# A change to a kernel

A Trainium2 kernel in raw Bass. Each change is traced through the code before it is run; then its result is given, and at the end why.

## The inputs

From the reference program:

~~~python
kernel_name = 'mk_gnn_resnorm_d1_gnn_r8_b42399'
_drawn_inputs = setup_inputs
def setup_inputs(seed: int=0):
    np.random.seed(seed)
    _w = jnp.asarray
    def _rec_inputs():
        import jax
        import jax.numpy as jnp
        _gk = jax.random.key(seed)
        x = -0.000202 + 1 * jax.random.normal(jax.random.fold_in(_gk, 1), (12500, 128), jnp.float32)
        _s = jax.random.randint(jax.random.fold_in(_gk, 2), (200000,), 0, 12500, jnp.int32)
        _d = jax.random.randint(jax.random.fold_in(_gk, 3), (200000,), 0, 12500, jnp.int32)
        _loop = jnp.arange(12500, dtype=jnp.int32)
        src = jnp.concatenate([_s, _d, _loop])
        dst = jnp.concatenate([_d, _s, _loop])
        _o = jnp.argsort(dst, stable=True)
        src = src[_o]
        dst = dst[_o]
        return (x, src, dst)
    x, src, dst = _rec_inputs()
    def _L0_gnn_setup():
        import jax, jax.numpy as jnp
        import numpy as np
        N_NODES = 6250
        N_EDGES = 100000
        IN_FEAT = 128
        OUT_FEAT = 128
        key = jax.random.key(seed)
        ks = jax.random.split(key, 9)
        s = 1.0 / np.sqrt(IN_FEAT)
        return {'x': jax.random.normal(ks[0], (N_NODES, IN_FEAT), dtype=jnp.float32), 'src': jax.random.randint(ks[1], (N_EDGES,), 0, N_NODES), 'dst': jax.random.randint(ks[2], (N_EDGES,), 0, N_NODES), 'W1': jax.random.uniform(ks[3], (IN_FEAT, OUT_FEAT), jnp.float32, -s, s), 'b1': jax.random.uniform(ks[4], (OUT_FEAT,), jnp.float32, -s, s), 'W2': jax.random.uniform(ks[5], (OUT_FEAT, 1), jnp.float32, -s, s), 'b2': jax.random.uniform(ks[6], (1,), jnp.float32, -s, s), 'W4': jax.random.uniform(ks[7], (IN_FEAT, OUT_FEAT), jnp.float32, -s, s), 'b4': jax.random.uniform(ks[8], (OUT_FEAT,), jnp.float32, -s, s)}
    _L0_gnn_all = _L0_gnn_setup()
    _L0_gnn_in = {k: v for k, v in _L0_gnn_all.items() if k in ('W1', 'b1', 'W2', 'b2', 'W4', 'b4')}
    del _L0_gnn_all
    return {'x': x, 'src': src, 'dst': dst, 'L0_gnn_W1': _L0_gnn_in['W1'], 'L0_gnn_b1': _L0_gnn_in['b1'], 'L0_gnn_W2': _L0_gnn_in['W2'], 'L0_gnn_b2': _L0_gnn_in['b2'], 'L0_gnn_W4': _L0_gnn_in['W4'], 'L0_gnn_b4': _L0_gnn_in['b4']}
def setup_inputs(seed=0):
    import zlib
    import numpy as np
    out = dict(_drawn_inputs(seed))
    spreads = {}
    factors = {'L0_gnn_b1': 26.638}
    for name, (base, spread) in spreads.items():
        noise = np.random.default_rng([zlib.crc32(name.encode()), seed]).standard_normal(out[name].shape)
        drawn = base * np.exp(spread * noise) if base else spread * noise
        out[name] = jnp.asarray(drawn.astype(out[name].dtype))
    for name, factor in factors.items():
        out[name] = (out[name] * factor).astype(out[name].dtype)
    return out
~~~

## The kernel

This version passes the check below. Parts that the changes do not touch are left out, as marked.

~~~python
import concourse.bass as bass
from concourse import mybir
from contextlib import ExitStack
FP32 = mybir.dt.float32
BF16 = mybir.dt.bfloat16
I32 = mybir.dt.int32
ALU = mybir.AluOpType
ACT = mybir.ActivationFunctionType
AX = mybir.AxisListType
# ... lines 10 to 27 stand in the diff
EARLY = 3
FULL = CHUNK + 102
PART = CHUNK - BATCH + 76
# ... lines 31 to 33 left out
HELD_ROW = 96
ROWS_AT = HELD - 5
# ... lines 36 to 39 left out
GT = 4
COLS = 8
BANKS = 2
PIECES = 4
HALVES = 2
# ... lines 45 to 47 left out
class Sizes:
    def __init__(self, nodes, edges):
# ... lines 50 to 53 left out
        self.chunks = len(self.starts) - 1
        self.batches = self.chunks * NB
# ... lines 56 to 63 left out
        self.row = {c: HELD_ROW + h for h, c in enumerate(self.held_chunks)}
        self.row.update({c: n for n, c in enumerate(others)})
        self.rows = HELD_ROW + HELD
        self.tiles = self.rows * K
        self.last_base = nodes - P
# ... lines 69 to 74 left out
        self.held = [c * NB for c in self.held_chunks]
# ... lines 76 to 80 left out
    def length(c):
        return BATCH + PART if Sizes.is_held(c) else FULL
class Chain:
    def __init__(self, eng, sem, before):
        self.eng, self.sem, self.count = eng, sem, before
    def __call__(self, ins):
        ins.then_inc(self.sem, 1)
        self.count = self.count + 1
        self.eng.wait_ge(self.sem, self.count)
def wait(eng, sem, value):
    if value > 0:
        eng.wait_ge(sem, value)
def build(nc, x, src, dst, W1, b1, W2, b2, W4, b4, x_cols, x_turned, held_src, src_rows, dst_rows_in, firsts, out):
    z = Sizes(x.shape[0], src.shape[0])
    with ExitStack() as ctx:
        def sb(name, shape, dt=FP32):
            return ctx.enter_context(nc.sbuf_tensor(name, shape, dt))
        def ps(name, shape, dt=FP32):
            return ctx.enter_context(nc.psum_tensor(name, shape, dt))
        def sem(name):
            return ctx.enter_context(nc.semaphore(name))
        def sems(name, n):
            return [sem(f"{name}{i}") for i in range(n)]
# ... lines 104 to 111 stand in the diff
        b1_col = sb("b1_col", [P, 1])
        b1_rows = sb("b1_rows", [P, F])
        b2_col = sb("b2_col", [P, 1])
        b4_rows = sb("b4_rows", [P, F])
        ones_col = sb("ones_col", [P, 1])
# ... lines 117 to 132 stand in the diff
        first_i = sb("first_i", [P, z.chunks], I32)
        row_base = sb("row_base", [P, 1])
        row_first = sb("row_first", [P, 1])
        row_gap = sb("row_gap", [P, 1])
        row_end = sb("row_end", [P, 1])
        row_cap = sb("row_cap", [P, 1])
# ... lines 139 to 152 stand in the diff
        held_x = sb("held_x", [P, HELD * BT, F])
# ... lines 154 to 162 stand in the diff
        logit = sb("logit", [P, 2, BT])
        scaled_x = edge_rows[:, SB * BT * P:].rearrange("p (s t f) -> p s t f", s=SB, t=BT)
# ... lines 165 to 173 stand in the diff
        mix = sb("mix", [P, F])
        y = sb("y", [P, F])
        stats = sb("stats", [P, 6])
# ... lines 177 to 179 left out
        bits = sb("bits", [P, 1], I32)
# ... lines 181 to 185 left out
        flag = sb("flag", [P, 1], I32)
        taken = [0]
        def in_arena(n):
            lo = taken[0]
            taken[0] = lo + n
            assert taken[0] <= RB * BT * 2 * F
            return arena[:, lo:lo + n]
        loops_out = in_arena(FULL).bitcast(I32)
# ... lines 194 to 196 left out
        row_dst = slots_of_x[:, ROWS_AT * BT * F:ROWS_AT * BT * F + FULL + 1].bitcast(I32)
        row_src = slots_of_x[:, SRC_AT * BT * F:SRC_AT * BT * F + FULL].bitcast(I32)
        ends = edge_rows[:, 0:FULL]
        turn_rows = edge_rows[:, 0:CHUNK]
        work = lists[:, 0:FULL]
        held_field = diff[:, :, :].rearrange("p t f -> p (t f)").bitcast(I32)
        fields = turn_rows[:, 0:z.tiles].bitcast(I32)
        rel_lin = loops_out.bitcast(BF16)[:, 0:CHUNK]
# ... lines 205 to 229 left out
        ps_z = [ps_both[:, 2 * GT * n:2 * GT * (n + 1), :] for n in range(2)]
# ... lines 231 to 238 left out
        def ps_window(c):
            bank = ps_win if c == 1 else turns[(c + 1) % 2]
            return bank[:, 2 * F:4 * F]
# ... lines 242 to 245 left out
        ps_bit = ps_rows.bitcast(I32)
        assert -(-FULL // PIECES) <= 2 * GT * F and FULL // HALVES <= 4 * GT * F and FULL % HALVES == 0
        ps_turn = [ps_z[n // 2][:, n % 2 * GT:n % 2 * GT + GT, :].rearrange("p t f -> p (t f)") for n in range(4)]
        ps_rel = [ps_z[n][:, 0:GT, :].rearrange("p t f -> p (t f)") for n in range(2)]
        def ps_wgt(g):
            lo = (g % 2) * BT
            return ps_log[:, lo:lo + tiles_of(g)]
        const_in = sem("const_in")
        w_in = sem("w_in")
        iota_done = sem("iota_done")
        const_chain = sem("const_chain")
        const_done = sem("const_done")
        held_src_in = sems("held_src_in", 2)
        rows_in = sem("rows_in")
        first_in = sem("first_in")
        base_chain = sem("base_chain")
# ... lines 262 to 271 stand in the diff
        act_chain = sem("act_chain")
        turn_rows_ready = sem("turn_rows_ready")
        src_ready = sem("src_ready")
# ... lines 275 to 278 left out
        group_in = sems("group_in", COLS)
        turned = sem("turned")
        turn_copied = sem("turn_copied")
        table_out = sems("table_out", STAGES)
        window_in = sems("window_in", 3)
# ... lines 284 to 295 stand in the diff
        heldT_copied = sem("heldT_copied")
        held_u_ready = sem("held_u_ready")
        held_u_copied = sem("held_u_copied")
        x_copied = sem("x_copied")
        gathered = sems("gathered", RB)
        away_ready = sem("away_ready")
# ... lines 302 to 314 left out
        rows_done = sem("rows_done")
        norm_chain = sem("norm_chain")
        y_ready = sem("y_ready")
        y_out = sems("y_out", 2)
# ... lines 319 to 323 left out
        sp_gate = sem("sp_gate")
# ... lines 325 to 330 left out
        g_ids_in = sems("g_ids_in", GU)
        g_x_in = sems("g_x_in", GU)
        g_added = sems("g_added", GU)
        g_node_in = sems("g_node_in", GU)
        g_node_out = sems("g_node_out", GU)
# ... lines 336 to 343 left out
        last_chunk = z.chunks - 1
        all_batches = z.batches + 1
        first_tiles = RB * BT
        def chunk_of(g):
            return min(g // NB, last_chunk)
        def chunk_and_place(g):
# ... lines 350 to 358 stand in the diff
        def end_of(c):
            return all_batches if c == last_chunk else (c + 1) * NB
        def tiles_of(g):
            return z.tail_tiles if g == z.batches else BT
        held_no = {g: h for h, g in enumerate(z.held)}
        ringed = [g for g in range(all_batches) if g not in held_no]
        place = {g: n for n, g in enumerate(ringed)}
# ... lines 366 to 369 left out
        def held_step(g):
            for h, at in enumerate(z.held):
                n = g - (z.held[h - 1] + 1 if h else 0)
                if g < at:
# ... lines 374 to 381 left out
        R, W = z.rows, FULL
        held_rows = slice(HELD_ROW, HELD_ROW + HELD)
        def place_bases(dve):
            v = nc.vector
            link = Chain(dve, base_chain, 0)
            dve.wait_ge(first_in, 16)
            c = z.chunks
            link(v.tensor_scalar(base_i[:, :], first_i[:, :], z.last_base, None, ALU.min))
            v.tensor_copy(base_f[:, :], base_i[:, :]).then_inc(base_ready, 1)
            dve.wait_ge(base_ready, 1)
            link(v.tensor_tensor(step[:, 1:c], base_f[:, 0:c - 1], base_f[:, 1:c], ALU.subtract))
        def place_rows(dve):
# ... lines 394 to 398 left out
            link(v.tensor_scalar(row_end[:, :], row_no[:, :], float(HELD_ROW), float(BATCH + PART - FULL),
                                 ALU.is_ge, ALU.mult))
            link(v.tensor_scalar(row_end[:, :], row_end[:, :], float(FULL), None, ALU.add))
            link(v.scalar_tensor_tensor(row_end[:, :], is_tail[:, :], float(z.left - FULL), row_end[:, :],
                                        ALU.mult, ALU.add))
            v.tensor_scalar(row_cap[:, :], is_tail[:, :], float(z.tail_tiles * P - CHUNK), float(CHUNK),
                            ALU.mult, ALU.add)
            link(v.tensor_scalar(row_last[:, :], is_tail[:, :], P - 1.0, None, ALU.add))
            dve.wait_ge(rows_in, 16 * 2)
            v.tensor_scalar(row_base[0:R, :], row_dst[0:R, 0:1], z.last_base, None, ALU.min)
            v.tensor_copy(row_first[0:HELD_ROW, :], row_dst[0:HELD_ROW, 0:1])
            v.tensor_copy(row_first[held_rows, :], row_dst[held_rows, BATCH:BATCH + 1])
            link(v.memset(loop_gaps[:, :], 0.0))
            for n in range(PIECES):
                lo, hi = n * W // PIECES, (n + 1) * W // PIECES
                place, differ = ps_place[0:R, 0:hi - lo], ps_differ[0:R, 0:hi - lo]
                link(v.tensor_scalar(place, row_dst[0:R, lo:hi], row_first[0:R, :], None, ALU.subtract))
                v.scalar_tensor_tensor(ends[0:R, lo:hi], row_dst[0:R, lo + 1:hi + 1], row_first[0:R, :], place,
                                       ALU.subtract, ALU.subtract)
                link(v.scalar_tensor_tensor(differ, row_src[0:R, lo:hi], row_first[0:R, :], place,
                                            ALU.subtract, ALU.not_equal))
                v.scalar_tensor_tensor(place, ends[0:R, lo:hi], 0.0, place, ALU.is_equal, ALU.mult)
                link(v.tensor_tensor(differ, ends[0:R, lo:hi], differ, ALU.mult))
                v.scalar_tensor_tensor(loops_out[0:R, lo:hi], row_src[0:R, lo:hi], float(FIELD), place,
                                       ALU.mult, ALU.add)
                link(v.tensor_reduce(loop_gaps[0:R, n:n + 1], differ, AX.X, ALU.max))
            v.tensor_reduce(extremes[0:R, 0:1], loop_gaps[0:R, :], AX.X, ALU.max)
            v.tensor_reduce(extremes[0:R, 1:2], ends[0:R, :], AX.X, ALU.max)
            v.tensor_reduce(extremes[0:R, 2:3], ends[0:R, :], AX.X, ALU.min)
            v.tensor_tensor(row_gap[0:R, :], row_first[0:R, :], row_base[0:R, :], ALU.subtract)
            v.tensor_tensor(extremes[0:R, 5:6], row_dst[0:R, W:W + 1], row_base[0:R, :], ALU.subtract)
            v.scalar_tensor_tensor(row_end[0:R, :], row_end[0:R, :], row_first[0:R, :], row_dst[0:R, W:W + 1],
# ... lines 431 to 438 stand in the diff
            link(v.tensor_scalar(none[0:R, :], none[0:R, :], row_gap[0:R, :], None, ALU.subtract))
            v.memset(loops_out[held_rows, 0:BATCH], 0).then_inc(rows_read, 1)
            dve.wait_ge(rows_read, 1)
            for bit in range(BITS):
                by = 1 << bit
                for n in range(HALVES):
                    lo, hi = n * W // HALVES, min((n + 1) * W // HALVES, W - by)
                    link(v.tensor_scalar(ps_bit[0:R, 0:hi - lo], loops_out[0:R, lo + by:hi + by], by, None,
                                         ALU.bitwise_and))
# ... lines 448 to 464 stand in the diff
            for n, lo in enumerate((0, P, CHUNK - P)):
                v.copy_predicated(loops_out[0:R, lo:lo + P], beyond[0:R, n, :], none[0:R, :])
                at = v.copy_predicated(work[0:R, lo:lo + P], beyond[0:R, n, :], none[0:R, :])
            at.then_inc(rows_closed, 1)
            dve.wait_ge(rows_closed, 1)
        TURNS = K // GT
        def take_lists(dve):
# ... lines 472 to 474 left out
            for n in range(TURNS):
                dve.wait_ge(lists_turned, n + 1)
                v.tensor_copy(to[:, n * GT:(n + 1) * GT, :],
                              ps_turn[n % 4][:, 0:GT * R].rearrange("p (t r) -> p t r", t=GT))\
                    .then_inc(lists_copied, 1)
            dve.wait_ge(lists_copied, TURNS)
# ... lines 481 to 492 stand in the diff
            s = k % COLS
            sp.dma_start(group_cols[:, s, :, :], x_turned[:, k * GT:(k + 1) * GT, :]).then_inc(group_in[s], 16)
        def copy_x(sp, k):
            each = z.nodes // z.groups
            sp.dma_start(table[k * each:(k + 1) * each, F:2 * F], x[k * each:(k + 1) * each, :]).then_inc(x_copied, 16)
        def project_group(pe, k):
            s, bank = k % COLS, ps_group[k % BANKS]
            pe.wait_ge(group_in[s], 16 * (k // COLS + 1))
            wait(pe, turn_copied, k - BANKS + 1)
            for t in range(GT):
                last = nc.tensor.matmul(bank[0:z.tp, t, :], group_cols[:, s, t, :], w14[:, 0:F],
                                        start=True, stop=True)
            last.then_inc(turned, 1)
        def copy_group(act, k):
            s = k % STAGES
            act.wait_ge(turned, k + 1)
            wait(act, table_out[s], 16 * (k // STAGES))
            act.sem_inc(act_gate, 1)
            nc.scalar.copy(group_u[0:z.tp, s, :, :], ps_group[k % BANKS][0:z.tp, :, :]).then_inc(turn_copied, 1)
            act.wait_ge(turn_copied, k + 1)
            act.dma_start(in_table(table, k)[:, :, 0:F], group_u[0:z.tp, s, :, :]).then_inc(table_out[s], 16)
        def turn_held(pe, h, q):
            pe.wait_ge(held_in, 16 * BT * HELD)
            wait(pe, held_u_copied, h * PAIRS + q)
            for t, e in enumerate(pair(q)):
                last = nc.tensor.transpose(ps_hid[:, t * P:(t + 1) * P], held_x[:, h * BT + e, :], ident[:, :])
            last.then_inc(heldT_ready, 1)
        def copy_heldT(act, h, q):
            n = len(pair(q))
            act.wait_ge(heldT_ready, h * PAIRS + q + 1)
            wait(act, held_u_ready, h * PAIRS + q)
            nc.scalar.copy(held_xT[:, 0:n, :], ps_hid[:, 0:n * P].rearrange("p (t e) -> p t e", e=P))\
                .then_inc(heldT_copied, 1)
        def project_held(pe, h, q):
            pe.wait_ge(heldT_copied, h * PAIRS + q + 1)
            for t, e in enumerate(pair(q)):
                last = nc.tensor.matmul(ps_hid[:, (2 + t) * P:(3 + t) * P], held_xT[:, t, :], w14[:, 0:F],
                                        start=True, stop=True)
            last.then_inc(held_u_ready, 1)
        def copy_held(act, h, q):
# ... lines 533 to 536 left out
            nc.scalar.copy(held_u[:, 2 * q:2 * q + n, :],
                           ps_hid[:, 2 * P:(2 + n) * P].rearrange("p (t f) -> p t f", f=F)).then_inc(held_u_copied, 1)
        def clamped(of, lo, hi, most):
# ... lines 540 to 567 stand in the diff
            sp.dma_start(window[:, c % 3, :], x[bass.ds(base, P), :]).then_inc(window_in[c % 3], 16)
        def store_result(sp, c):
            sp.wait_ge(y_ready, c + 1)
            if c:
                sp.wait_ge(y_out[(c - 1) % 2], 16 * ((c - 1) // 2 + 1))
            sp.sem_inc(sp_gate, 1)
            base = clamped(base_i, c, c + 1, z.last_base)[0]
            sp.dma_start(out[bass.ds(base, P), :], yout[:, c % 2, :]).then_inc(y_out[c % 2], 16)
        def windows_sync(sp):
# ... lines 577 to 579 left out
            sp.dma_start(first_i[:, :], firsts.rearrange("(a b) -> a b", a=1).to_broadcast([P, z.chunks]))\
# ... lines 581 to 585 left out
            sp.dma_start(row_src[0:z.rows, :], src_rows).then_inc(rows_in, 16)
            sp.dma_start(row_dst[0:z.rows, :], dst_rows_in).then_inc(rows_in, 16)
            for to, what in ((w2[:, :], W2),
                             (b1_rows[:, :], b1.rearrange("(a o) -> a o", a=1).to_broadcast([P, F])),
                             (b4_rows[:, :], b4.rearrange("(a o) -> a o", a=1).to_broadcast([P, F])),
                             (w2_rows[:, :], W2.rearrange("f a -> a f").to_broadcast([P, F])),
                             (b1_col[:, :], b1.rearrange("(p a) -> p a", a=1)),
                             (b2_col[:, :], b2.rearrange("(a o) -> a o", a=1).to_broadcast([P, 1]))):
                sp.dma_start(to, what).then_inc(const_in, 16)
            sp.wait_ge(base_ready, 1)
            sp.sem_inc(sp_gate, 1)
            for c in range(2):
                load_window(sp, c)
            for k in range(z.groups):
                copy_x(sp, k)
                if k + COLS < z.groups:
# ... lines 602 to 623 stand in the diff
            for q in range(2):
                sp.wait_ge(y_out[q], 16 * len(range(q, last_chunk + 1, 2)))
            sp.sem_inc(sp_gate, 1)
        def windows_gpsimd(pool):
            for h, g in enumerate(z.held):
                if h in (0, EARLY):
                    pool.wait_ge(held_src_in[h // EARLY], 16)
                    pool.sem_inc(pool_gate, 1)
                if h == SRC_AT:
                    pool.wait_ge(rows_read, 1)
                    pool.sem_inc(pool_gate, 1)
                if h in PACE:
                    pool.wait_ge(turned, PACE[h])
                    pool.sem_inc(pool_gate, 1)
                for t in range(BT):
                    ids = bass.IndirectOffsetOnAxis(ap=held_at[:, h * BT + t:h * BT + t + 1], axis=0)
# ... lines 640 to 644 left out
            pool.sem_inc(pool_gate, 1)
            for n, g in enumerate(ringed):
                if n >= RB:
                    pool.wait_ge(scaled, ringed[n - RB] + 1)
                    pool.sem_inc(pool_gate, 1)
                if n >= 2:
                    pool.wait_ge(z_ready, ringed[n - 2] + 1)
                for t in range(tiles_of(g)):
                    at = first_tile(g) + t
                    ids = bass.IndirectOffsetOnAxis(ap=src_at[:, at:at + 1], axis=0)
                    nc.gpsimd.indirect_dma_start(gath[:, slot_of(g) + t, :], None, table, ids)\
# ... lines 656 to 668 stand in the diff
                pe.wait_ge(sums_out, c)
                nc.tensor.matmul(ps_sums(c), carry_sel[:, c % 2, :], sums[:, :], start=False, stop=False)
            def add_up(g):
                b = g % SB
                c, j = chunk_and_place(g)
                stop = g + 1 == end_of(c)
# ... lines 675 to 677 left out
                for t in range(tiles_of(g)):
                    last = nc.tensor.matmul(ps_sums(c), hot_en[:, b, t, :], scaled_x[:, b, t, :],
                                            start=(j == 0 and t == 0), stop=(stop and t == tiles_of(g) - 1))
                last.then_inc(summed, 1)
            def project_window(c):
                pe.wait_ge(window_in[c % 3], 32 * (c // 3 + 1))
                wait(pe, win_read, c)
                wait(pe, sums_out, c - 2)
                nc.tensor.matmul(ps_window(c), winT[:, c % 2, :], w14[:, :], start=True, stop=True)\
                    .then_inc(win_ready, 1)
            def turn_lists():
                pe.wait_ge(turn_rows_ready, 1)
                for n in range(TURNS):
                    wait(pe, lists_copied, n - 3)
                    for t in range(GT):
                        at = (n * GT + t) * P
                        last = nc.tensor.transpose(ps_turn[n % 4][:, t * R:(t + 1) * R], turn_rows[0:R, at:at + P],
                                                   ident[0:R, 0:R])
                    last.then_inc(lists_turned, 1)
# ... lines 697 to 708 left out
            for g in range(all_batches):
# ... lines 710 to 712 left out
                if j == 2 and c + 2 <= last_chunk:
# ... lines 714 to 721 left out
                    if step_no == 2:
                        project_held(pe, h, q)
        def windows_scalar(act):
# ... lines 725 to 746 stand in the diff
                wait(act, summed, g + 1 - SB)
                act.wait_ge(logit_ready, g + 1)
                nc.scalar.activation(ps_wgt(g), logit[:, b, 0:n], ACT.Sigmoid, bias=b2_col[:, :])\
# ... lines 750 to 762 stand in the diff
                link = Chain(act, act_chain, 0)
                act.wait_ge(rows_closed, 1)
                link(nc.scalar.activation(turn_rows[0:R, :], loops_out[0:R, 0:CHUNK], ACT.Relu, bias=row_gap[0:R, :]))
                nc.scalar.copy(turn_rows[held_rows, 0:BATCH], held_field[held_rows, :]).then_inc(turn_rows_ready, 1)
                link(nc.scalar.activation(rel_lin[0:R, :], work[0:R, 0:CHUNK], ACT.Relu, bias=row_gap[0:R, :]))
                nc.scalar.copy(rel_lin[held_rows, 0:BATCH], held_field[held_rows, :]).then_inc(rel_lin_ready, 1)
            def copy_rel():
# ... lines 770 to 797 stand in the diff
                if g % DB == 0 and g + 3 + DB < all_batches:
                    load_dst_rows((g + 2) // DB + 2)
                if held_step(g):
# ... lines 801 to 805 left out
        def inverse_root(link):
            v = nc.vector
            link(v.tensor_scalar(var[:, :], mv[:, 1:2], EPS, None, ALU.add))
            v.tensor_scalar(neg_half[:, :], var[:, :], -0.5, None, ALU.mult)
            link(v.tensor_scalar(bits[:, :], var[:, :].bitcast(I32), 1, None, ALU.logical_shift_right))
            link(v.tensor_scalar(rstd[:, :].bitcast(I32), bits[:, :], -1.0, float(0x5F3759DF), ALU.mult, ALU.add))
            for _ in range(3):
                link(v.scalar_tensor_tensor(square[:, :], rstd[:, :], rstd[:, :], neg_half[:, :],
                                            ALU.mult, ALU.mult))
                link(v.scalar_tensor_tensor(rstd[:, :], square[:, :], 1.5, rstd[:, :], ALU.add, ALU.mult))
        ROWS, NORM = 4, 9
        def windows_vector(dve):
            v = nc.vector
            def difference(g):
# ... lines 820 to 827 left out
                v.tensor_tensor(ps_z[b][:, 0:n, :], ps_z[b][:, 0:n, :], u, ALU.subtract).then_inc(z_read, 1)
                dve.wait_ge(z_read, g + 1)
            def weigh(g):
                b, n = g % 2, tiles_of(g)
                wait(dve, logit_ready, g)
                v.scalar_tensor_tensor(diff[:, 0:n, :], ps_z[b][:, 0:n, :], 0.0,
                                       w2_rows[:, :].rearrange("p (a f) -> p a f", a=1).to_broadcast([P, n, F]),
                                       ALU.max, ALU.mult).then_inc(relu_ready, 1)
            def add_logit(g):
                b, n = g % 2, tiles_of(g)
                wait(dve, wgt_col_ready, g - 1)
                dve.wait_ge(relu_ready, g + 1)
                v.tensor_reduce(logit[:, b, 0:n], diff[:, 0:n, :], AX.X, ALU.add).then_inc(logit_ready, 1)
            def one_hot_rows(g):
                b, n, lo = g % SB, tiles_of(g), first_tile(g)
                wait(dve, summed, g + 1 - SB)
                v.tensor_tensor(hot_en[:, b, 0:n, :],
                                ps_col.rearrange("p (a n) -> p a n", a=1).to_broadcast([P, n, P]),
                                rel[:, lo:lo + n].rearrange("p (t a) -> p t a", a=1).to_broadcast([P, n, P]),
                                ALU.is_equal).then_inc(hot_en_ready, 1)
            def scale_rows(g):
                b, n = g % 2, tiles_of(g)
                rows = held_x[:, held_no[g] * BT:held_no[g] * BT + n, :] if g in held_no else \
                    gath[:, slot_of(g):slot_of(g) + n, F:2 * F]
                dve.wait_ge(wgt_ready, g + 1)
                v.tensor_tensor(scaled_x[:, g % SB, 0:n, 0:F], rows,
                                ps_wgt(g).rearrange("p (t a) -> p t a", a=1).to_broadcast([P, n, F]), ALU.mult)\
                    .then_inc(scaled, 1)
            def take_sums(c):
                dve.wait_ge(summed, end_of(c))
# ... lines 858 to 874 stand in the diff
            def finish_rows(c):
                link = Chain(dve, rows_chain, c * ROWS)
                dve.wait_ge(sums_out, c + 1)
                dve.wait_ge(win_read, c + 1)
                link(v.tensor_scalar(plus_one[:, :], sums[:, F:SW], 1.0, None, ALU.add))
                link(v.scalar_tensor_tensor(mix[:, :], window[:, c % 3, :], plus_one[:, 0:1],
                                            sums[:, 0:F], ALU.mult, ALU.subtract))
                v.scalar_tensor_tensor(y[:, :], lin[:, c % 3, :], plus_one[:, 1:2],
                                       mix[:, :], ALU.mult, ALU.add).then_inc(rows_done, 1)
                dve.wait_ge(rows_done, c + 1)
                link(v.bn_stats(stats[:, :], y[:, :]))
                dve.sem_inc(dve_gate, 1)
                link(v.bn_aggr(mv[:, :], stats[:, :]))
            def normalise(c):
                link = Chain(dve, norm_chain, c * NORM)
                inverse_root(link)
                dve.sem_inc(dve_gate, 1)
                wait(dve, y_out[c % 2], 16 * (c // 2))
                v.scalar_tensor_tensor(yout[:, c % 2, :], y[:, :], mv[:, 0:1], rstd[:, :].to_broadcast([P, F]),
                                       ALU.subtract, ALU.mult).then_inc(y_ready, 1)
            def judge():
                n = z.rows
# ... lines 897 to 916 stand in the diff
            place_rows(dve)
            judge()
# ... lines 919 to 936 stand in the diff
                    take_window(1)
                if j == 3 and c + 2 <= last_chunk:
                    take_window(c + 2)
# ... lines 940 to 947 stand in the diff
                    normalise(c - 1)
                if j == 2 and c < last_chunk:
                    select_carry(c + 1)
            take_sums(last_chunk)
            finish_rows(last_chunk)
            normalise(last_chunk)
        def constants_gpsimd(pool):
            nc.gpsimd.iota(col_minus_row[:, :], [[1, P]], base=0, channel_multiplier=-1,
                           allow_small_or_imprecise_dtypes=True).then_inc(iota_done, 1)
            nc.gpsimd.iota(row_no[:, :], [[0, 1]], base=0, channel_multiplier=1,
                           allow_small_or_imprecise_dtypes=True).then_inc(iota_done, 1)
# ... lines 959 to 971 stand in the diff
            dve.wait_ge(const_done, 1)
        def check_tensor(pe):
            pe.wait_ge(judged, 1)
            nc.tensor.matmul(ps_log[0:1, 0:1], bad[:, :], ones_col[:, :], start=True, stop=True)\
                .then_inc(total_ready, 1)
        def check_vector(dve):
            link = Chain(dve, flag_chain, 0)
# ... lines 979 to 990 left out
        def general_sync(sp):
# ... lines 992 to 1000 left out
            sp.sem_inc(g_tile, 1)
# ... lines 1002 to 1007 left out
            def node(n, i, u):
                sp.dma_start(g_acc[0:G, :], acc[bass.ds(n * G, G), :]).then_inc(g_node_in[u], 16)
                sp.dma_start(g_x[0:G, :], x[bass.ds(n * G, G), :]).then_inc(g_node_in[u], 16)
                sp.wait_ge(g_y_ready, n + 1)
                sp.dma_start(out[bass.ds(n * G, G), :], yout[0:G, 0, :]).then_inc(g_node_out[u], 16)
                sp.wait_ge(g_node_out[u], 16 * (i + 1))
                sp.sem_inc(sp_gate, 1)
# ... lines 1015 to 1017 left out
        def general_gpsimd(pool):
            def edge(t, i, u):
                pool.wait_ge(g_ids_in[u], 32 * (i + 1))
                pool.sem_inc(pool_gate, 1)
# ... lines 1022 to 1026 left out
                pool.sem_inc(pool_gate, 1)
# ... lines 1028 to 1031 left out
                pool.sem_inc(g_tile, 1)
# ... lines 1033 to 1059 left out
        def general_scalar(act):
            def edge(t, i, u):
                act.wait_ge(g_thetaT_ready, t + 1)
                nc.scalar.copy(g_thetaT[:, 0:G], ps_rel[1][:, 0:G]).then_inc(g_thetaT_copied, 1)
# ... lines 1064 to 1069 left out
            def node(n, i, u):
                act.wait_ge(g_xT_ready, n + 1)
                nc.scalar.copy(g_xT[:, 0:G], ps_rel[1][:, 0:G]).then_inc(g_xT_copied, 1)
            edge_tiles(act, edge)
            node_tiles(act, node)
        def general_vector(dve):
# ... lines 1076 to 1104 left out
            def node(n, i, u):
# ... lines 1106 to 1113 left out
                dve.sem_inc(dve_gate, 1)
                link(v.bn_aggr(mv[0:G, :], stats[0:G, :]))
                inverse_root(link)
                v.tensor_scalar(yout[0:G, 0, :], y[0:G, :], mv[0:G, 0:1], rstd[0:G, :],
                                ALU.subtract, ALU.mult).then_inc(g_y_ready, 1)
# ... lines 1119 to 1151 left out
def lay_out(inputs):
# ... lines 1153 to 1157 left out
    dst_rows = _np.zeros((z.rows, FULL + 1), dst.dtype)
    after = _np.append(dst, dst.dtype.type(z.nodes))
    at = {r: (z.starts[c], z.length(c)) for c, r in z.row.items()}
    at[z.tail_row] = (z.starts[-1], z.left)
    for r in range(z.rows):
        lo, n = at.get(r, at[0])
# ... lines 1164 to 1186 left out
~~~

## The check

Each version is built for the chip and then run in the instruction-level simulator with its race detector on. The run must end, and the outputs must be finite and agree with the reference within bounds. A version can fail by a data race, a semaphore race, a deadlock, NaN or inf, wrong values, a read of memory that it has not written, or a refusal by the build. The simulator fills memory that was never written with NaN and refuses most reads of bytes that still belong to an earlier tile.

## Change 1, to the kernel above

~~~diff
--- before.py
+++ after.py
@@ -10,18 +10,14 @@
 P = 128
 F = 128
 EPS = 1e-5
-ROUND = 12582912.0
 BT = 7
 NB = 4
 K = BT * NB
 CHUNK = K * P
 BATCH = BT * P
-NEAR = 42
-WK = 3 * NEAR
 SW = F + 2
 RB = 6
 SB = 3
-SLOTS = 4
 DB = 2
 HELD = 21
 EVERY = 5
@@ -104,8 +100,6 @@
         acc = nc.dram_tensor("acc", (z.nodes + P, F + 1), FP32, kind="Internal").ap()
         table = nc.dram_tensor("table", (z.nodes, 2 * F), FP32, kind="Internal").ap()
         rel_of = nc.dram_tensor("rel_of", (z.rows, CHUNK), BF16, kind="Internal").ap()
-        near_of = nc.dram_tensor("near_of", (z.rows, NB), FP32, kind="Internal").ap()
-        parts_of = nc.dram_tensor("parts_of", (SLOTS, 3 * P, F), BF16, kind="Internal").ap()
         w14 = sb("w14", [P, 2 * F])
         w2 = sb("w2", [P, 1])
         w2_rows = sb("w2_rows", [P, F])
@@ -117,16 +111,12 @@
         ident = sb("ident", [P, P])
         col_minus_row = sb("col_minus_row", [P, P])
         row_no = sb("row_no", [P, 1])
-        part_no = sb("part_no", [P, 1])
-        node_no = sb("node_no", [P, 1])
+        minus_row = sb("minus_row", [P, 1])
         before = sb("before", [P, P])
         lists = sb("lists", [P, z.tiles + z.tiles // 2], I32)
         src_at = lists[:, 0:z.tiles]
         rel = lists[:, z.tiles:z.tiles + z.tiles // 2].bitcast(BF16)
         held_at = sb("held_at", [P, HELD * BT], I32)
-        near_all = sb("near_all", [P, z.rows * NB])
-        near_row = sb("near_row", [P, z.rows * NB], I32)
-        neg_ids = sb("neg_ids", [P, z.rows * NB])
         base_i = sb("base_i", [P, z.chunks], I32)
         base_f = sb("base_f", [P, z.chunks])
         step = sb("step", [P, z.chunks])
@@ -139,14 +129,11 @@
         row_last = sb("row_last", [P, 1])
         is_tail = sb("is_tail", [P, 1])
         end_at = sb("end_at", [P, 3])
-        near_lin = sb("near_lin", [P, NB])
-        last_lin = sb("last_lin", [P, NB])
-        held_ends = sb("held_ends", [P, 2])
         none = sb("none", [P, P], I32)
         beyond = sb("beyond", [P, 3, P], I32)
-        extremes = sb("extremes", [P, 10])
+        extremes = sb("extremes", [P, 8])
         loop_gaps = sb("loop_gaps", [P, PIECES])
-        wrong = sb("wrong", [P, 12])
+        wrong = sb("wrong", [P, 10])
         bad = sb("bad", [P, 1])
         arena = sb("arena", [P, RB * BT * 2 * F])
         gath = arena[:, :].rearrange("p (t f) -> p t f", f=2 * F)
@@ -154,9 +141,8 @@
         held_u = sb("held_u", [P, BT, F])
         held_xT = sb("held_xT", [P, 2, P])
         dst_rows = sb("dst_rows", [P, 2, DB * BATCH], BF16)
-        parts = sb("parts", [P, 2 * NB, F], BF16)
         away = sb("away", [P, 2, BATCH], BF16)
-        hot_ne = sb("hot_ne", [P, 2, BATCH], BF16)
+        hot_ne = sb("hot_ne", [P, 2, BATCH])
         edge_rows = sb("edge_rows", [P, SB * BT * (P + SW)])
         hot_en = edge_rows[:, 0:SB * BT * P].rearrange("p (s t n) -> p s t n", s=SB, t=BT)
         diff = sb("diff", [P, BT, F])
@@ -165,9 +151,7 @@
         window = sb("window", [P, 3, F])
         winT = sb("winT", [P, 2, P])
         lin = sb("lin", [P, 3, F])
-        own = sb("own", [P, F])
-        rest = sb("rest", [P, F])
-        stage = sb("stage", [P, 2, 3, F], BF16)
+        own = sb("own", [P, 2, F])
         carry_sel = sb("carry_sel", [P, 2, P])
         sums = sb("sums", [P, SW])
         plus_one = sb("plus_one", [P, 2])
@@ -262,10 +246,6 @@
         base_ready = sem("base_ready")
         rows_link = sem("rows_link")
         rows_read = sem("rows_read")
-        near_lin_ready = sem("near_lin_ready")
-        near_of_out = sem("near_of_out")
-        near_in = sem("near_in")
-        near_ready = sem("near_ready")
         rel_lin_ready = sem("rel_lin_ready")
         rel_of_out = sem("rel_of_out")
         rows_closed = sem("rows_closed")
@@ -284,12 +264,6 @@
         win_ready = sem("win_ready")
         own_ready = sem("own_ready")
         win_read = sem("win_read")
-        high_ready = sem("high_ready")
-        rest_ready = sem("rest_ready")
-        mid_ready = sem("mid_ready")
-        low_ready = sem("low_ready")
-        parts_out = sems("parts_out", 2)
-        parts_in = sems("parts_in", 2 * NB)
         rows_of_dst_in = sems("rows_of_dst_in", 2)
         held_in = sem("held_in")
         heldT_ready = sem("heldT_ready")
@@ -350,9 +324,6 @@
             return chunk_of(g), g - chunk_of(g) * NB
         def row_and_place(g):
             return (z.tail_row, 0) if g == z.batches else (z.row[g // NB], g % NB)
-        def near_no(g):
-            r, j = row_and_place(g)
-            return r * NB + j
         def first_tile(g):
             r, j = row_and_place(g)
             return r * K + j * BT
@@ -431,8 +402,6 @@
                                    ALU.add, ALU.subtract)
             link(v.tensor_scalar(held_field[held_rows, :], row_dst[held_rows, 0:BATCH], row_base[held_rows, :], None,
                                  ALU.subtract))
-            v.tensor_scalar(held_ends[held_rows, :], row_dst[held_rows, 0:2 * (BATCH - 1):BATCH - 1],
-                            row_base[held_rows, :], None, ALU.subtract)
             v.tensor_scalar(work[held_rows, 0:BATCH], ends[held_rows, 0:BATCH], float(NONE), None, ALU.mult)
             link(v.tensor_tensor(extremes[0:R, 3:4], row_end[0:R, :], row_cap[0:R, :], ALU.subtract))
             link(v.tensor_tensor(held_field[held_rows, :], held_field[held_rows, :], work[held_rows, 0:BATCH], ALU.max))
@@ -448,17 +417,8 @@
                     link(v.copy_predicated(loops_out[0:R, lo:hi], ps_bit[0:R, 0:hi - lo],
                                            loops_out[0:R, lo + by:hi + by]))
             link(v.tensor_scalar(work[0:R, 0:CHUNK], loops_out[0:R, 0:CHUNK], NONE, None, ALU.bitwise_and))
-            firsts_of = work[0:R, 0:CHUNK].rearrange("p (j e) -> p j e", e=BATCH)
-            v.tensor_scalar(last_lin[0:R, 0:NB - 1], firsts_of[:, 0:NB - 1, BATCH - 1], row_gap[0:R, :], None, ALU.add)
-            link(v.tensor_scalar(near_lin[0:R, :], firsts_of[:, :, 0], row_gap[0:R, :], 0.0, ALU.add, ALU.max))
-            link(v.tensor_scalar(near_lin[0:R, :], near_lin[0:R, :], float(P - NEAR), None, ALU.min))
-            v.tensor_copy(last_lin[held_rows, 0:1], held_ends[held_rows, 1:2])
-            v.tensor_scalar(near_lin[held_rows, 0:1], held_ends[held_rows, 0:1], 0.0, float(P - NEAR), ALU.max, ALU.min)\
-                .then_inc(near_lin_ready, 1)
-            dve.wait_ge(near_lin_ready, 1)
             for n, at in enumerate((0, P, CHUNK - P)):
                 v.tensor_scalar(end_at[0:R, n:n + 1], row_end[0:R, :], float(at), None, ALU.subtract)
-            link(v.tensor_copy(last_lin[0:R, NB - 1:NB], extremes[0:R, 5:6]))
             for n in range(3):
                 at = v.tensor_scalar(beyond[0:R, n, :], ps_col[0:R, :], end_at[0:R, n:n + 1], None, ALU.is_ge)
             link(at)
@@ -481,12 +441,6 @@
             link = Chain(dve, lists_chain, 0)
             link(v.tensor_scalar(fields, src_at, NONE, None, ALU.bitwise_and))
             v.tensor_scalar(src_at, src_at, 8, None, ALU.logical_shift_right).then_inc(src_ready, 1)
-        def place_near(dve):
-            v = nc.vector
-            dve.wait_ge(near_in, 16)
-            v.tensor_scalar(near_row[:, :], near_all[:, :], 3.0, None, ALU.mult).then_inc(near_ready, 1)
-            v.tensor_scalar(neg_ids[:, :], near_all[:, :], node_no[:, :], -1.0, ALU.add, ALU.mult)\
-                .then_inc(near_ready, 1)
         def in_table(a, k):
             return a.rearrange("(p i) f -> p i f", i=z.each)[:, k * GT:(k + 1) * GT, :]
         def load_group(sp, k):
@@ -540,28 +494,6 @@
             return nc.values_load_multi_w_load_instructions(
                 of[0:1, lo:hi], engines=[mybir.EngineType.SP], min_val=0, max_val=most,
                 skip_runtime_bounds_check_because="place_bases clamps it to this range")[1]
-        def load_parts(sp, g, row):
-            buf = g % (2 * NB)
-            sp.dma_start(parts[0:WK, buf, :], parts_of[chunk_of(g) % SLOTS, bass.ds(row, WK), :])\
-                .then_inc(parts_in[buf], 16)
-        def store_parts(sp, c):
-            sp.wait_ge(low_ready, c + 1)
-            sp.sem_inc(sp_gate, 1)
-            sp.dma_start(parts_of[c % SLOTS, :, :].rearrange("(p m) f -> p m f", m=3), stage[:, c % 2, :, :])\
-                .then_inc(parts_out[c % 2], 16)
-            if 0 < c < last_chunk:
-                wait(sp, rows_done, c - 1)
-                sp.wait_ge(win_ready, c)
-                sp.sem_inc(sp_gate, 1)
-                load_window(sp, c + 1)
-            sp.wait_ge(parts_out[c % 2], 16 * (c // 2 + 1))
-            sp.sem_inc(sp_gate, 1)
-            lo, hi = c * NB, end_of(c)
-            rows = clamped(near_row, near_no(lo), near_no(lo) + NB, 3 * (P - NEAR))
-            if c == last_chunk:
-                rows = rows + clamped(near_row, near_no(z.batches), near_no(z.batches) + 1, 3 * (P - NEAR))
-            for g in range(lo, hi):
-                load_parts(sp, g, rows[g - lo])
         def load_window(sp, c):
             base = clamped(base_i, c, c + 1, z.last_base)[0]
             sp.dma_start(winT[:, c % 2, :], x_cols[:, bass.ds(base, P)]).then_inc(window_in[c % 3], 16)
@@ -602,22 +534,15 @@
                     sp.wait_ge(turned, k + 1)
                     sp.sem_inc(sp_gate, 1)
                     load_group(sp, k + COLS)
-            sp.wait_ge(near_lin_ready, 1)
-            sp.sem_inc(sp_gate, 1)
-            sp.dma_start(near_of, near_lin[0:z.rows, :]).then_inc(near_of_out, 16)
-            sp.wait_ge(near_of_out, 16)
-            sp.sem_inc(sp_gate, 1)
-            sp.dma_start(near_all[:, :], near_of.rearrange("(a r) j -> a (r j)", a=1).to_broadcast([P, z.rows * NB]))\
-                .then_inc(near_in, 16)
             sp.wait_ge(rel_lin_ready, 1)
             sp.sem_inc(sp_gate, 1)
             sp.dma_start(rel_of, rel_lin[0:z.rows, :]).then_inc(rel_of_out, 16)
-            sp.wait_ge(near_ready, 1)
-            sp.sem_inc(sp_gate, 1)
-            store_parts(sp, 0)
             for c in range(last_chunk + 1):
-                if c < last_chunk:
-                    store_parts(sp, c + 1)
+                if 0 < c < last_chunk:
+                    wait(sp, rows_done, c - 1)
+                    sp.wait_ge(win_ready, c)
+                    sp.sem_inc(sp_gate, 1)
+                    load_window(sp, c + 1)
                 if c:
                     store_result(sp, c - 1)
             store_result(sp, last_chunk)
@@ -656,13 +581,13 @@
                         .then_inc(gathered[place[g] % RB], 16)
         def windows_tensor(pe):
             def own_side(g):
-                b, buf = g % 2, g % (2 * NB)
+                b, c = g % 2, chunk_of(g)
                 wait(pe, relu_ready, g - 1)
-                pe.wait_ge(parts_in[buf], 16 * (g // (2 * NB) + 1))
+                pe.wait_ge(own_ready, c + 1)
                 pe.wait_ge(hot_ready, g + 1)
                 for t in range(tiles_of(g)):
-                    last = nc.tensor.matmul(ps_z[b][:, t, :], hot_ne[0:WK, b, t * P:(t + 1) * P],
-                                            parts[0:WK, buf, :], start=True, stop=True)
+                    last = nc.tensor.matmul(ps_z[b][:, t, :], hot_ne[:, b, t * P:(t + 1) * P], own[:, c % 2, :],
+                                            start=True, stop=True)
                 last.then_inc(z_ready, 1)
             def carry(c):
                 pe.wait_ge(carry_ready, c)
@@ -725,22 +650,22 @@
             def load_dst_rows(p):
                 r, j = row_and_place(p * DB)
                 n = sum(tiles_of(g) for g in range(p * DB, min(all_batches, (p + 1) * DB))) * P
-                nc.scalar.dma_start(dst_rows[0:WK, p % 2, 0:n],
-                                    rel_of[r:r + 1, j * BATCH:j * BATCH + n].to_broadcast([WK, n]))\
+                nc.scalar.dma_start(dst_rows[:, p % 2, 0:n],
+                                    rel_of[r:r + 1, j * BATCH:j * BATCH + n].to_broadcast([P, n]))\
                     .then_inc(rows_of_dst_in[p % 2], 16)
             def distance(g):
                 b, p, lo = g % 2, g // DB, g % DB * BATCH
                 n = tiles_of(g) * P
                 wait(act, hot_ready, g - 1)
                 act.wait_ge(rows_of_dst_in[p % 2], 16 * (p // 2 + 1))
-                nc.scalar.activation(away[0:WK, b, 0:n], dst_rows[0:WK, p % 2, lo:lo + n], ACT.Abs,
-                                     bias=neg_ids[0:WK, near_no(g):near_no(g) + 1]).then_inc(away_ready, 1)
+                nc.scalar.activation(away[:, b, 0:n], dst_rows[:, p % 2, lo:lo + n], ACT.Abs,
+                                     bias=minus_row[:, :]).then_inc(away_ready, 1)
             def one_hot(g):
                 b = g % 2
                 n = tiles_of(g) * P
                 wait(act, z_ready, g - 1)
                 act.wait_ge(away_ready, g + 1)
-                nc.scalar.activation(hot_ne[0:WK, b, 0:n], away[0:WK, b, 0:n], ACT.Relu, bias=ones_col[0:WK, :],
+                nc.scalar.activation(hot_ne[:, b, 0:n], away[:, b, 0:n], ACT.Relu, bias=ones_col[:, :],
                                      scale=-1.0).then_inc(hot_ready, 1)
             def gate(g):
                 b, n = g % 2, tiles_of(g)
@@ -750,13 +675,6 @@
                     .then_inc(wgt_ready, 1)
                 nc.scalar.activation(scaled_x[:, g % SB, 0:n, F], logit[:, b, 0:n], ACT.Sigmoid, bias=b2_col[:, :])\
                     .then_inc(wgt_col_ready, 1)
-            def high(c):
-                act.wait_ge(own_ready, c + 1)
-                wait(act, parts_out[c % 2], 16 * (c // 2))
-                nc.scalar.copy(stage[:, c % 2, 0, :], own[:, :]).then_inc(high_ready, 1)
-            def mid(c):
-                act.wait_ge(rest_ready, c + 1)
-                nc.scalar.copy(stage[:, c % 2, 1, :], rest[:, :]).then_inc(mid_ready, 1)
             for k in range(z.groups):
                 copy_group(act, k)
             def close_rows():
@@ -770,28 +688,19 @@
                 act.wait_ge(lists_chain, 1)
                 nc.scalar.copy(rel, fields).then_inc(lists_ready, 1)
             close_rows()
-            high(0)
             act.wait_ge(rel_of_out, 16)
             act.sem_inc(act_gate, 1)
             for p in range(2):
                 load_dst_rows(p)
             copy_rel()
-            mid(0)
             act.wait_ge(const_in, 16 * 6)
-            act.wait_ge(near_ready, 2)
             for g in range(3):
                 distance(g)
                 one_hot(g)
             load_dst_rows(2)
             for g in range(all_batches):
                 c, j = chunk_and_place(g)
-                if j == 1 and c < last_chunk:
-                    mid(c + 1)
                 gate(g)
-                if g == 0:
-                    high(1)
-                if j == 3 and c + 2 <= last_chunk:
-                    high(c + 2)
                 if g + 3 < all_batches:
                     distance(g + 3)
                     one_hot(g + 3)
@@ -858,17 +767,9 @@
                 v.tensor_copy(sums[:, :], ps_sums(c)).then_inc(sums_out, 1)
             def take_window(c):
                 dve.wait_ge(win_ready, c + 1)
-                wait(dve, low_ready, c)
-                v.tensor_tensor(own[:, :], ps_window(c)[:, 0:F], b1_rows[:, :], ALU.add).then_inc(own_ready, 1)
+                v.tensor_tensor(own[:, c % 2, :], ps_window(c)[:, 0:F], b1_rows[:, :], ALU.add).then_inc(own_ready, 1)
                 wait(dve, rows_done, c - 2)
                 v.tensor_tensor(lin[:, c % 3, :], ps_window(c)[:, F:2 * F], b4_rows[:, :], ALU.add).then_inc(win_read, 1)
-            def take_high(c):
-                dve.wait_ge(high_ready, c + 1)
-                v.tensor_tensor(rest[:, :], own[:, :], stage[:, c % 2, 0, :], ALU.subtract).then_inc(rest_ready, 1)
-            def low(c):
-                dve.wait_ge(mid_ready, c + 1)
-                v.tensor_tensor(stage[:, c % 2, 2, :], rest[:, :], stage[:, c % 2, 1, :], ALU.subtract)\
-                    .then_inc(low_ready, 1)
             def select_carry(c):
                 v.tensor_scalar(carry_sel[:, c % 2, :], col_minus_row[:, :], step[:, c:c + 1], None,
                                 ALU.is_equal).then_inc(carry_ready, 1)
@@ -897,20 +798,16 @@
                 link = Chain(dve, judge_chain, 0)
                 v.tensor_reduce(extremes[:, 6:7], step[:, 1:z.chunks], AX.X, ALU.max)
                 v.tensor_reduce(extremes[:, 7:8], step[:, 1:z.chunks], AX.X, ALU.min)
-                v.scalar_tensor_tensor(row_cap[0:n, :], is_tail[0:n, :], float(CHUNK), row_end[0:n, :],
-                                       ALU.mult, ALU.add)
+                link(v.scalar_tensor_tensor(row_cap[0:n, :], is_tail[0:n, :], float(CHUNK), row_end[0:n, :],
+                                            ALU.mult, ALU.add))
                 v.tensor_tensor(extremes[0:n, 5:6], extremes[0:n, 5:6], row_last[0:n, :], ALU.subtract)
-                link(v.scalar_tensor_tensor(last_lin[0:n, :], last_lin[0:n, :], P - 1.0, near_lin[0:n, :],
-                                            ALU.min, ALU.subtract))
-                v.tensor_reduce(extremes[0:n, 8:9], last_lin[0:n, :], AX.X, ALU.max)
-                v.tensor_reduce(extremes[0:n, 9:10], last_lin[0:n, :], AX.X, ALU.min)
                 link(v.tensor_scalar(extremes[0:n, 4:5], row_cap[0:n, :], CHUNK - P + 1.0, None, ALU.subtract))
-                for w, (e, most) in enumerate(((0, 0.0), (1, 1.0), (3, 0.0), (5, 0.0), (6, 0.0), (8, NEAR - 1.0))):
+                for w, (e, most) in enumerate(((0, 0.0), (1, 1.0), (3, 0.0), (5, 0.0), (6, 0.0))):
                     v.tensor_scalar(wrong[:, w:w + 1], extremes[:, e:e + 1], most, None, ALU.is_gt)
-                for w, (e, least) in enumerate(((2, 0.0), (4, 0.0), (7, -float(P)), (9, 0.0))):
-                    v.tensor_scalar(wrong[:, 6 + w:7 + w], extremes[:, e:e + 1], least, None, ALU.is_lt)
-                v.tensor_scalar(wrong[:, 10:11], base_f[:, 0:1], 0.0, None, ALU.not_equal)
-                link(v.tensor_scalar(wrong[:, 11:12], base_f[:, last_chunk:z.chunks], float(z.last_base), None,
+                for w, (e, least) in enumerate(((2, 0.0), (4, 0.0), (7, -float(P)))):
+                    v.tensor_scalar(wrong[:, 5 + w:6 + w], extremes[:, e:e + 1], least, None, ALU.is_lt)
+                v.tensor_scalar(wrong[:, 8:9], base_f[:, 0:1], 0.0, None, ALU.not_equal)
+                link(v.tensor_scalar(wrong[:, 9:10], base_f[:, last_chunk:z.chunks], float(z.last_base), None,
                                      ALU.not_equal))
                 v.tensor_reduce(bad[:, :], wrong[:, :], AX.X, ALU.add).then_inc(judged, 1)
             place_bases(dve)
@@ -919,18 +816,13 @@
             dve.wait_ge(const_in, 16 * 6)
             take_window(0)
             take_lists(dve)
-            take_high(0)
-            place_near(dve)
             dve.wait_ge(lists_ready, 1)
             v.memset(scaled_x[:, :, :, F + 1:SW], 1.0)
-            low(0)
             check_vector(dve)
             for g in range(all_batches):
                 c, j = chunk_and_place(g)
                 difference(g)
                 weigh(g)
-                if j == 1 and c < last_chunk:
-                    low(c + 1)
                 one_hot_rows(g)
                 add_logit(g)
                 if g == 0:
@@ -940,8 +832,6 @@
                 if j == 1 and c:
                     take_sums(c - 1)
                 scale_rows(g)
-                if j == 0 and c < last_chunk:
-                    take_high(c + 1)
                 if j == 1 and c:
                     finish_rows(c - 1)
                 if j == 2 and c:
@@ -959,13 +849,10 @@
         def constants_vector(dve):
             v = nc.vector
             dve.wait_ge(iota_done, 2)
-            link = Chain(dve, const_chain, 0)
             v.tensor_scalar(ident[:, :], col_minus_row[:, :], 0.0, None, ALU.is_equal)
             v.tensor_scalar(before[:, :], col_minus_row[:, :], 0.0, None, ALU.is_lt)
             v.tensor_scalar(ps_col, col_minus_row[:, :], row_no[:, :], None, ALU.add)
-            link(v.tensor_scalar(part_no[:, :], row_no[:, :], 1.0, 1.0 / 3.0, ALU.subtract, ALU.mult))
-            link(v.tensor_scalar(node_no[:, :], part_no[:, :], ROUND, None, ALU.add))
-            link(v.tensor_scalar(node_no[:, :], node_no[:, :], ROUND, None, ALU.subtract))
+            v.tensor_scalar(minus_row[:, :], row_no[:, :], -1.0, None, ALU.mult)
             v.memset(ones_col[:, :], 1.0)
             v.memset(hot_ne[:, :, :], 0.0)
             v.tensor_scalar(spare_row[:, :], row_no[:, :], float(z.nodes), None, ALU.add).then_inc(const_done, 1)
~~~

### Trace

1. Hunks in order.
- Constants `ROUND`, `NEAR`, `WK`, `SLOTS` go; DRAM `near_of`, `parts_of` go.
- SBUF: `part_no`, `node_no`, `near_*`, `neg_ids`, `last_lin`, `held_ends`, `parts`, `rest`, `stage` go. `minus_row` [P,1] comes. `extremes` is 8 wide, `wrong` 10. `hot_ne` becomes fp32. `own` becomes [P,2,F].
- Semaphores of the near and parts paths go.
- `place_rows` loses the `held_ends`, `near_lin` and `last_lin` instructions, with their links and the `near_lin_ready` wait.
- `place_near`, `load_parts`, `store_parts` go; `load_window` moves into the SP result loop.
- PE `own_side` reads `own[:, c % 2, :]` under `own_ready`.
- ACT `distance` and `one_hot` use all 128 partitions, `distance` with `minus_row`; `high` and `mid` go.
- DVE `take_window` writes `own[:, c % 2, :]`; `take_high` and `low` go; `judge` is re-indexed; `constants_vector` loses its chain.

2. Space. `hot_ne` grows from 3584 to 7168 bytes per partition. `parts` gives back 8 × 128 × 2 = 2048 bytes and `stage` 1536, and three arrays of `z.rows * NB` 4-byte words go, with rows = 96 + 21 = 117, so 5616 bytes. `own` at 1024 bytes equals the old `own` plus `rest`. SBUF use falls.

3. `own` reuse. Does `take_window(c + 2)` overwrite half c % 2 while PE still reads it? It runs at j == 3 of chunk c. `difference(g)` comes first in that iteration; its opening lines are left out, but it ends by updating `ps_z[b]` and incrementing `z_read`. A read of PE's result there needs `z_ready` at g + 1. For c = 0, g = 3, the matmuls of batches 0 to 3 are then finished, and batches 4 to 7 read half 1. At g = 0 `take_window(1)` fills half 1. PE waits `own_ready` >= c + 1: 1 for batches 0 to 3, 2 for batch 4. The last chunk's extra batch uses the same half, and no later window follows. The halves hold, subject to that unseen wait.

4. Operands. `hot_ne` and `own` are both fp32, as are `hot_en` and `scaled_x` in `add_up`. The product is [128 × 128] by 128 columns, 7 tiles into `ps_z`, each `start=True, stop=True`. The one-hot has a single 1 per edge, since the distance |dst − p| is a small integer, exact in bf16, and `Relu(1 − away)` is 1 only at zero distance. A marker of 255 gives zero in every row. Values look right.

5. `minus_row`: who writes it before ACT reads? DVE writes it after `iota_done` >= 2, before the instruction that increments `const_done`, and DVE waits for that. `rows_closed` is incremented later and ACT waits for it in `close_rows` before any `distance`. `ones_col` takes the same path. In `constants_vector` no remaining instruction reads another's output, so losing `const_chain` there costs nothing.

6. SP order. The load of window c + 1 now sits in iteration c, ahead of `store_result(c - 1)`. For c = 1: `win_ready` >= 1, then window 2 goes into `winT` half 0, which window 0 has left. For c = 2: `rows_done` >= 1 and `win_ready` >= 2, after `store_result(0)`, which needs `y_ready` 1 from `normalise(0)` at batch 6. PE projects window 3 around batch 6, and DVE needs `z_ready` 7 and sums through batch 3, among others, to reach that. Is there a cycle? None appears if batch 6's own side is issued ahead, and ACT running three batches ahead fits that; the PE loop's order is left out. Window 3 goes to `window` slot 0, last read by `finish_rows(0)`, covered by `rows_done` 1. The last trip, c = last_chunk − 1, loads last_chunk.

7. `judge`. The new link on `row_cap` orders it before `extremes[0:n, 4:5]` is formed. The 5:6 update and the 6 and 7 reductions precede a link before `wrong` reads them. `wrong` columns run 0 to 4, 5 to 7, 8, 9: ten, all written. This is sound.

8. `place_rows`, around the removed lines. What remains after the masking of `work` is: `v.tensor_scalar(end_at[0:R, n:n + 1], row_end[0:R, :], float(at), None, ALU.subtract)` for n = 0, 1, 2, then at once `at = v.tensor_scalar(beyond[0:R, n, :], ps_col[0:R, :], end_at[0:R, n:n + 1], None, ALU.is_ge)` for n = 0, 1, 2, then `link(at)`. Does anything wait between the writes of `end_at` and its reads as a pointer scalar? Before the change, `link(v.tensor_copy(last_lin[0:R, NB - 1:NB], extremes[0:R, 5:6]))` stood between. That link waited for an instruction after the three writes and so covered them. It is deleted, and none of the three writes carries an increment. The link on `work` comes earlier and covers none of them.

9. Does program order on DVE suffice? The Trainium skill's VectorE page ("VectorE: DVE Perf Modes") says the drain does not make a same-engine read after write safe, and a `[P,1]` result used as the next op's scalar is read stale without a semaphore. It also says one intervening op removed the stale read in the measurement. By hand: writes e0, e1, e2, then reads b0, b1, b2. Between e0 and b0 stand two ops; likewise for e1 and b1, and e2 and b2. Silicon might therefore return good values. The check has a race detector, though, and needs an ordering by wait. The kernel's own discipline points the same way: `add_logit` waits `relu_ready` although `one_hot_rows` stands between `weigh` and the reduction. Here six bytes-sharing accesses (three writes, three reads) have no semaphore between them.

10. Other unlinked pairs nearby: the read of `row_end` follows earlier links. `copy_predicated` reads `beyond` after `link(at)`, which is placed on the last of the three. `work` and `loops_out` are linked before it. Only `end_at` is exposed.

11. Weighing. The space, the `own` halves, the SP order and the judge all hold as printed. The unordered read of `end_at` occurs on every run, once in `place_rows`, ahead of the batch loop. Values are likely right, so the forecast is a reported data race on `end_at` between two VectorE instructions.

Verdict before the run: it fails with a data race (chance of passing: 8 in 100).

### Result

The version failed with a data race.

~~~text
RaceCondition: Single-core race (core 0)
READ(end_at) without proper synchronization with prior op WRITE(end_at) which is DVE instruction #92, but this READ is only synchronized with DVE instructions through #91.
Prior Instruction I-30103 : DVE TensorScalarPtr wait:S[rows_link]>=54 out=[dt.float32@end_at_set:[[3, 117], [1, 1]]] in=[dt.float32@row_end_set:[[1, 117], [1, 1]], 0] op0=AluOpType.subtract reverse0=False op1=AluOpType.bypass reverse1=False apply_transpose=False is_tensor_scalar_addr=False is_scalar_tensor_tensor=False is_tensor_tensor_scan=False negate_second_output=False 
Current Instruction I-30106 : DVE TensorScalarPtr out=[dt.int32@beyond_set:[[384, 117], [1, 128]]] in=[dt.float32@ps_log_set+128:[[512, 117], [1, 128]], dt.float32@end_at_set:[[3, 117], [1, 1]]] op0=AluOpType.is_ge reverse0=False op1=AluOpType.bypass reverse1=False apply_transpose=False is_tensor_scalar_addr=False is_scalar_tensor_tensor=False is_tensor_tensor_scan=False negate_second_output=False 
~~~

## Trying a fix

Step 8 found it: DVE instruction #92 is the first `end_at` write, I-30103, and I-30106 is the first `beyond` read, synchronized only through #91. One `link` on the third write must replace the deleted `last_lin` link, covering all three writes.

~~~diff
--- before.py
+++ after.py
@@ -419,5 +419,6 @@
             link(v.tensor_scalar(work[0:R, 0:CHUNK], loops_out[0:R, 0:CHUNK], NONE, None, ALU.bitwise_and))
             for n, at in enumerate((0, P, CHUNK - P)):
-                v.tensor_scalar(end_at[0:R, n:n + 1], row_end[0:R, :], float(at), None, ALU.subtract)
+                ends_set = v.tensor_scalar(end_at[0:R, n:n + 1], row_end[0:R, :], float(at), None, ALU.subtract)
+            link(ends_set)
             for n in range(3):
                 at = v.tensor_scalar(beyond[0:R, n, :], ps_col[0:R, :], end_at[0:R, n:n + 1], None, ALU.is_ge)
~~~

The third `end_at` write now increments the chain, and DVE waits for it before any `beyond` read; the earlier two writes are covered as `link(at)` covers all of `beyond`. No storage changes, and `Chain` adjusts its own count. The main risk is a fault hidden so far: `load_window` now follows a `store_result`, so a cycle through the unprinted PE order remains possible, though batches issued ahead make it unlikely. Chance of passing: 83 in 100.

The patched version passed the check.

The run confirms that one `link(ends_set)` orders the three `end_at` writes before their reads, and that no fault hidden behind the first one fails the check; it was not run on a chip. The patch cures the fault and gives up no part of the change. The forecast's word on batches issued ahead rested on the left-out PE loop. `const_chain` is left without a printed use, and could go if no left-out line uses it.

## Why change 1 failed

In the check a VectorE read needs a wait or an explicit drain that covers VectorE's prior write: the message shows none here, and the VectorE page says that the per-op DRAIN does not make such a read safe. The deleted link protected these lines only by its place after them; the copy itself never touched `end_at`. VectorE's queue is strict FIFO (PSUM page), so one wait suffices.

For a chip the case is unclear: the VectorE page reports one intervening op removing the stale read, and two stand here.

The trace in hindsight. The forecast was right. Step 8 decided it, by asking what still waited between the writes of `end_at` and their reads. Step 9 rightly weighed the two intervening ops against the checker's demand for a wait. Step 3 rested on the left-out opening of `difference`, step 6 on the left-out PE loop order, and step 4 on a marker value of 255 whose definition is not printed. The patched version keeps the new `own` halves, SP order, fp32 `hot_ne` and `judge`, and passes, so those doubts close for the simulator.

To carry over. When a change deletes a linked instruction from a same-engine chain, find the reads it leaves exposed: list every earlier unlinked write that its wait covered, including writes to buffers the deleted instruction never touched, and check their next readers.
